# A change to a kernel

A Trainium2 kernel in raw Bass. Each change is traced through the code before it is run; then its result is given, and at the end why.

## The inputs

From the reference program:

~~~python
kernel_name = 'mk_adaln_d1_jaxref_r8_c516b9'
~~~

The reference program's inputs, by name, type and shape:

~~~text
L0_attn_x: float32 [2, 512, 256]
L0_attn_in_proj_w: float32 [1288, 256]
L0_attn_conv_w: float32 [768, 1, 4]
L0_attn_conv_b: float32 [768]
L0_attn_A_log: float32 [8]
L0_attn_D: float32 [8]
L0_attn_dt_bias: float32 [8]
L0_attn_norm_w: float32 [512]
L0_attn_out_proj_w: float32 [256, 512]
L0_ffn_Wg: float32 [256, 8]
L0_ffn_W1: float32 [8, 256, 352]
L0_ffn_W3: float32 [8, 256, 352]
L0_ffn_W2: float32 [8, 352, 256]
L0_ffn_sw1: float32 [256, 352]
L0_ffn_sw3: float32 [256, 352]
L0_ffn_sw2: float32 [352, 256]
L0_c: float32 [2, 256]
L0_wmod: float32 [256, 1536]
~~~

## The kernel

This version passes the check below. Parts that the changes do not touch are left out, as marked.

~~~python
from contextlib import ExitStack
import concourse.bass as bass
from concourse import mybir
P = 128
D = 256
KD = D // P
NB = 2
L = 512
NT = NB * L // P
TB = L // P
DI = 512
MD = DI // P
NH = 8
HD = DI // NH
NS = 128
Q = 64
NQ = P // Q
TAPS = 4
MC = MD + 2
DPROJ = 2 * DI + 2 * NS + NH
NE = 8
EB = 4
CAP = NB * L // NE
HID = 352
JH = 3
HJ = [0, P, HID - P]
DUP = HJ[1] + P - HJ[2]
EPS = 1e-5
C_CW = 0
C_CB = C_CW + MC * TAPS
C_NW = C_CB + MC
C_D = C_NW + MD
C_AL = C_D + MD
C_DB = C_AL + NH
C_C = C_DB + NH
C_WG = C_C + KD * NB
NPACK = C_WG + KD * NE
SA, CA, GA, SB, CB, GB = range(6)
def build(nc, x, in_w, out_w, pack, wmod, w1, w3, w2, sw1, sw3, sw2, out):
    f32, f32r, bf16, i32 = mybir.dt.float32, mybir.dt.float32r, mybir.dt.bfloat16, mybir.dt.int32
    ALU, ACT, AX = mybir.AluOpType, mybir.ActivationFunctionType, mybir.AxisListType
    mod_rows = nc.dram_tensor("mod_rows", (NB, 4, D), f32, kind="Internal").ap()
    xd = nc.dram_tensor("xd", (NE * CAP + NB * L, D), f32, kind="Internal").ap()
    oe = nc.dram_tensor("oe", (NE * CAP, D), f32, kind="Internal").ap()
    with ExitStack() as ctx:
        def sb(name, shape, dt=f32):
            return ctx.enter_context(nc.sbuf_tensor(name, shape, dt))
        def sem(name):
            return ctx.enter_context(nc.semaphore(name))
        ident = sb("ident", [P, P])
# ... lines 51 to 56 left out
        ones_b = sb("ones_b", [P, P], bf16)
        neg_half = sb("neg_half", [P, NH])
        euler = sb("euler", [P, NT * NH])
        rank = sb("rank", [P, TB, NE])
        slot0 = sb("slot0", [P, TB, NE])
        spill = sb("spill", [P, NT])
        zero = sb("zero", [P, D])
        pk = sb("pk", [P, NPACK])
        xs = sb("xs", [P, NT, D])
        wm = sb("wm", [P, KD, 6 * D])
        shw1 = sb("shw1", [P, KD, HID])
        shw3 = sb("shw3", [P, KD, HID])
        shw2 = sb("shw2", [P, JH, D])
        ew1 = sb("ew1", [P, EB, KD, HID])
        ew3 = sb("ew3", [P, EB, KD, HID])
        ew2 = sb("ew2", [P, EB, JH, D])
        sc = sb("sc", [P, KD * NB])
        mcol = sb("mcol", [P, 2 * NB * KD])
        mrow = sb("mrow", [P, NB, 4, D])
        shw2g = sb("shw2g", [P, NB, JH, D])
        stats = sb("stats", [P, NT, 6])
        stats2 = sb("stats2", [P, 6])
        mv = sb("mv", [P, NT, 2])
        ve = sb("ve", [P, NT])
        rstd = sb("rstd", [P, NT])
        mv2 = sb("mv2", [P, NT, 2])
        ve2 = sb("ve2", [P, NT])
        rstd2 = sb("rstd2", [P, NT])
        xn = sb("xn", [P, NT, D])
        h2 = xn
        cent = sb("cent", [P, D])
        hT = sb("hT", [P, KD, NB * L])
        acc = sb("acc", [P, 3, L])
        xcT = sb("xcT", [P, MC, NB * L])
        zs = sb("zs", [P, MD, NB * L])
        NDT = NT * NH
# ... lines 93 to 117 left out
        cnts = sb("cnts", [P, NT, NE])
        cnt = sb("cnt", [P, NT])
        keep = sb("keep", [P, NT])
        flat = sb("flat", [P, NT])
        dlt = sb("dlt", [P, NT])
        dest = sb("dest", [P, NT], i32)
        src = sb("src", [P, NT], i32)
        ex = sb("ex", [P, NT, NE])
        es = sb("es", [P, NT])
        gate = sb("gate", [P, NT])
        sg = acc
        shact = wm_flat.rearrange("p (j n) -> p j n", j=JH)
        eact = sb("eact", [P, 2, HID])
        xg = zs[:, 0:2, :].rearrange("p m (e d) -> p (m e) d", d=D)
        oes = zs[:, 2:4, :].rearrange("p m (e d) -> p (m e) d", d=D)
        gath = xcT[:, 0:2, :].rearrange("p m (t d) -> p (m t) d", d=D)
        res = xcT[:, 2:4, :].rearrange("p m (t d) -> p (m t) d", d=D)
        with ExitStack() as mixer:
            def sb_mixer(name, shape):
                return mixer.enter_context(nc.sbuf_tensor(name, shape, f32))
            win = sb_mixer("win", [P, KD, DPROJ])
# ... lines 139 to 160 left out
        bank = [ctx.enter_context(nc.psum_tensor(f"bank{i}", [P, 512], f32))[:, :] for i in range(8)]
        SEG, ST, X, BG, YD, YOFF, YT, MISC = range(8)
# ... lines 163 to 171 left out
        g_ps = bank[BG][:, P:P + Q]
        h2T_ps = bank[BG][:, P + Q:P + Q + D]
        up_bank = [(0, 1), (5, 6)]
        down_bank = [3, 4]
        xdT_ps = bank[MISC][:, 0:KD * P]
        actT_ps = bank[X][:, 0:JH * P]
        sd_bank = [0, 1, 5, 6]
        s_pack, s_x = sem("pack_in"), [sem(f"x{t}_in") for t in range(NT)]
        s_wma, s_wmb = sem("wmod_a_in"), sem("wmod_b_in")
        s_winx, s_winz = sem("winx_in"), sem("winz_in")
        s_wo, s_shw, s_sh2 = sem("wo_in"), sem("shared_up_in"), sem("shared_down_in")
        s_ewu = [sem(f"expert{e}_up_in") for e in range(NE)]
        s_ewd = [sem(f"expert{e}_down_in") for e in range(NE)]
        s_rowout, s_rowin = sem("mod_rows_out"), sem("mod_rows_in")
        s_zeroed, s_scat, s_xg = sem("xd_zeroed"), sem("scattered"), [sem(f"slots{q}_in") for q in range(NE // 2)]
        s_oeout, s_gath, s_out = sem("expert_out"), [sem(f"gathered{t}") for t in range(NT)], sem("stored")
# ... lines 188 to 193 left out
        s_sq, s_h2T = sem("y_squared"), sem("h2T")
# ... lines 195 to 199 left out
        s_ve, s_xn, s_mcol, s_conv = sem("variance"), sem("x_normed"), sem("mod_cols"), sem("conv_done")
        s_nabs, s_dt, s_wog = sem("neg_abs"), sem("time_steps"), sem("wo_gated")
        s_m, s_xdt, s_gm = sem("m_matrix"), sem("x_dt"), sem("g_masked")
        s_yoffe, s_y, s_st = sem("yoff_scaled"), sem("y_sum"), sem("states")
        s_sqs, s_cent = sem("squares_summed"), sem("x_centred")
        s_ydx, s_rv, s_x1, s_ve2, s_h2 = sem("y_plus_dx"), sem("mean_square"), sem("x1"), sem("variance2"), sem("h2_rows")
        s_sh, s_oh, s_dest, s_gate = sem("logits_shifted"), sem("one_hot"), sem("slots"), sem("gates")
        s_pre = sem("shared_added")
        s_act, s_oes, s_fin = sem("up_act"), sem("expert_rows"), sem("final_rows")
        p_mc, p_mt, p_hT, p_dt, p_proj = sem("p_mod_cols"), sem("p_mod_rows"), sem("p_hT"), sem("p_dt"), sem("p_proj")
        p_small, p_xtok, p_bg, p_seg = sem("p_small"), sem("p_x_tokens"), sem("p_b_g"), sem("p_seg")
        p_yd, p_yoff, p_st, p_yT, p_ssq, p_out = sem("p_y_diag"), sem("p_y_off"), sem("p_state"), sem("p_yT"), sem("p_sum_squares"), sem("p_out")
        p_h2T, p_lg, p_pos = sem("p_h2T"), sem("p_logits"), sem("p_positions")
        p_actT = sem("p_act_T")
        p_up, p_xdT, p_dn, p_sd = sem("p_up"), sem("p_slots_T"), sem("p_down"), sem("p_shared_down")
        block = ctx.enter_context(nc.Block())
        def tok(c):
            return slice(c * P, (c + 1) * P)
        def seq(b):
            return slice(b * L, (b + 1) * L)
        def decays_before(c, q):
            return NQ * c + q + 1 - (c // TB + 1)
        PROJ = [0, 1, MC, 2, 3, MC + 1, 4, 5, MC + 2, MC + 3]
        NPROJ = MC + MD
        def place(b, q):
            return b * NPROJ + PROJ.index(q)
        UPS = [("shared", b, j) for b in range(NB) for j in range(JH)] + [("expert", e, 0) for e in range(NE)]
        NSH = NB * JH
        @block.sync
        def _(sp):
# ... lines 230 to 234 left out
            for t in range(TB):
                sp.dma_start(xs[:, t, :], xv[:, t, :]).then_inc(s_x[t], 16)
            sp.dma_start(win[:, :, DI:DPROJ], wiv[:, :, DI:DPROJ]).then_inc(s_winx, 16)
            for t in range(TB, NT):
                sp.dma_start(xs[:, t, :], xv[:, t, :]).then_inc(s_x[t], 16)
            sp.dma_start(wm[:, :, 2 * D:6 * D], wmv[:, :, 2 * D:6 * D]).then_inc(s_wmb, 16)
            sp.dma_start(win[:, :, 0:DI], wiv[:, :, 0:DI]).then_inc(s_winz, 16)
# ... lines 242 to 246 left out
            sp.wait_ge(s_rowout, 16)
            sp.dma_start(mrow[:, :, :, :].rearrange("p b a d -> p (b a d)"),
                         mod_rows.rearrange("b q d -> (b q d)").partition_broadcast(P)).then_inc(s_rowin, 16)
            sp.dma_start(shw2[:, 0:2, :], sw2[0:2 * P, :].rearrange("(j p) n -> p j n", p=P)).then_inc(s_sh2, 16)
            sp.dma_start(shw2[DUP:P, 2, :], sw2[2 * P:HID, :]).then_inc(s_sh2, 16)
            sp.wait_ge(s_const, 1)
            for e in range(NE):
                sp.dma_start(xd[e * CAP:(e + 1) * CAP, :], zero[:, :]).then_inc(s_zeroed, 16)
            sp.wait_ge(s_pad, 1)
            def load_up(e):
                q = e % EB
                if e >= EB:
                    sp.wait_ge(s_wr, 2 * (e - EB + 1))
                sp.dma_start(ew1[:, q, :, :], w1[e].rearrange("(k p) n -> p k n", p=P)).then_inc(s_ewu[e], 16)
                sp.dma_start(ew3[:, q, :, :], w3[e].rearrange("(k p) n -> p k n", p=P)).then_inc(s_ewu[e], 16)
            def load_down(e):
                q = e % EB
                if e >= EB:
                    sp.wait_ge(s_w2, e - EB + 1)
                sp.dma_start(ew2[:, q, 0:2, :], w2[e, 0:2 * P, :].rearrange("(j p) n -> p j n", p=P)).then_inc(s_ewd[e], 16)
                sp.dma_start(ew2[DUP:P, q, 2, :], w2[e, 2 * P:HID, :]).then_inc(s_ewd[e], 16)
            for e in range(EB):
                load_up(e)
                load_down(e)
            sp.wait_ge(s_scat, 16 * NT)
            for q in range(NE // 2):
                sp.dma_start(xg[:, 2 * q:2 * q + 2, :],
                             xd[2 * q * CAP:(2 * q + 2) * CAP, :].rearrange("(e p) d -> p e d", p=P)).then_inc(s_xg[q], 16)
            load_up(EB)
            load_up(EB + 1)
            load_down(EB)
            load_down(EB + 1)
            load_up(EB + 2)
            load_up(EB + 3)
            for e in range(NE):
                if e in (1, 2):
                    load_down(EB + e + 1)
                sp.wait_ge(s_oes, e + 1)
                sp.dma_start(oe[e * CAP:(e + 1) * CAP, :], oes[:, e, :]).then_inc(s_oeout, 16)
            ov = out.rearrange("b (t p) d -> (b t) p d", p=P)
            for t in range(NT):
                sp.wait_ge(s_fin, t + 1)
                sp.dma_start(ov[t], res[:, t, :]).then_inc(s_out, 16)
            sp.wait_ge(s_out, 16 * NT)
        @block.gpsimd
        def _(pool):
            chained = [0]
            def then_wait(ins):
                chained[0] += 1
                ins.then_inc(s_pc, 1)
                pool.wait_ge(s_pc, chained[0])
            pool.memset(zero[:, :], 0.0)
            pool.memset(neg_half[:, :], -0.5)
            pool.memset(euler[:, :], 2.718281828459045)
            pool.memset(ones_b[:, :], 1.0)
            pool.memset(ones[:, :], 1.0)
            pool.memset(half[:, :, :], 1.0)
            then_wait(pool.memset(ident[:, :], 0.0))
# ... lines 305 to 318 left out
            pool.affine_select(out=half[:, :, :], in_=half[:, :, :], compare_op=ALU.is_ge, fill=0.0, base=Q - 1,
                               pattern=[[Q, NQ], [0, P]], channel_multiplier=-1)
            then_wait(pool.affine_select(out=le2v, in_=le2v, compare_op=ALU.is_ge, fill=0.0, base=0,
                                         pattern=[[-Q, NQ], [0, Q]], channel_multiplier=1))
            pool.tensor_tensor(le[:, :], le2[:, 0:Q], le2[:, Q:P], ALU.add)
# ... lines 324 to 327 left out
            pool.iota(spill[:, :], pattern=[[P, NT]], base=NE * CAP, channel_multiplier=1,
                      allow_small_or_imprecise_dtypes=True).then_inc(s_const, 1)
            for b in range(NB):
                pool.wait_ge(s_ve, b + 1)
# ... lines 332 to 352 left out
            def masked_a(c):
                if c >= 2:
                    pool.wait_ge(p_seg, c - 1)
                pool.tensor_tensor(al[:, c % 2, :, :], le[:, :].unsqueeze(1).to_broadcast([P, NH, Q]),
                                   a[:, c, :].unsqueeze(2).to_broadcast([P, NH, Q]), ALU.mult).then_inc(s_al, 1)
            def rest_decay(c):
                pool.wait_ge(s_xdt, c + 1)
                pool.wait_ge(s_dec, c // TB + 1)
                if c >= 2:
                    pool.wait_ge(p_st, NQ * (c - 1))
                pool.tensor_tensor(xdd[:, c % 2, :].rearrange("p (h d) -> p h d", h=NH),
                                   xdt[:, c % 2, :].rearrange("p (h d) -> p h d", h=NH),
                                   dec[:, c // TB, 1, c % TB, :].unsqueeze(2).to_broadcast([P, NH, HD]),
                                   ALU.mult).then_inc(s_xdd, 1)
# ... lines 367 to 375 left out
            def gated(c):
                pool.wait_ge(s_ydx, c + 1)
                pool.wait_ge(s_zs, MD * (c // TB + 1))
                if c >= 2:
                    pool.wait_ge(p_out, c - 1)
                pool.tensor_tensor(yg[:, c % 2, :, :], ydx[:, c % 2, :, :], zs[:, :, tok(c)], ALU.mult).then_inc(s_yg, 1)
            pool.wait_ge(s_dt, 1)
            masked_a(0)
# ... lines 384 to 391 left out
            def rrms(c):
                pool.wait_ge(s_rv, c + 1)
                pool.tensor_tensor(rr[:, c:c + 1], rv[:, c:c + 1], neg_half[:, 0:1], ALU.pow).then_inc(s_rr, 1)
            def norm2(c):
                pool.wait_ge(s_ve2, c + 1)
                pool.tensor_tensor(rstd2[:, c:c + 1], ve2[:, c:c + 1], neg_half[:, 0:1], ALU.pow).then_inc(s_rstd2, 1)
            def scatter(b):
                pool.wait_ge(s_dest, b + 1)
                pool.wait_ge(s_zeroed, 16 * NE)
                for t in range(b * TB, (b + 1) * TB):
                    pool.indirect_dma_start(out=xd, out_offset=bass.IndirectOffsetOnAxis(ap=dest[:, t:t + 1], axis=0),
                                            in_=h2[:, t, :], in_offset=None).then_inc(s_scat, 16)
            rest_decay(0)
            rest_decay(1)
            for c in range(NT):
                decayed_state(c, 1)
                if c + 1 < NT:
                    if c == 0:
# ... lines 410 to 428 left out
            norm2(NT - 1)
            def down_weights_rest(e):
                pool.wait_ge(s_w2h, e + 1)
                pool.tensor_tensor(w2r[:, e % 2, :, :], ew2[:, e % EB, :, :], w2h[:, e % 2, :, :],
                                   ALU.subtract).then_inc(s_w2, 1)
            scatter(0)
            scatter(1)
            for e in range(NE):
                down_weights_rest(e)
            pool.wait_ge(s_oeout, 16 * NE)
            for t in range(NT):
                pool.indirect_dma_start(out=gath[:, t, :], out_offset=None, in_=oe,
                                        in_offset=bass.IndirectOffsetOnAxis(ap=src[:, t:t + 1], axis=0)).then_inc(s_gath[t], 16)
        @block.scalar
        def _(act):
            act.wait_ge(s_pack, 16)
            act.activation(sc[:, :], pk[:, C_C:C_C + KD * NB], ACT.Silu).then_inc(s_sc, 1)
            act.wait_ge(s_mcol, 1)
            def hT_out(b):
# ... lines 448 to 462 left out
            def conv_silu(i):
                b, m = divmod(i, MC)
                act.wait_ge(s_conv, i + 1)
                act.activation(xcT[:, m, seq(b)], acc[:, i % 3, :], ACT.Silu).then_inc(s_xc, 1)
            def z_silu(b, m):
                n = place(b, MC + m)
                act.wait_ge(p_proj, n + 1)
                act.activation(zs[:, m, seq(b)], bank[proj_bank[n % 4]], ACT.Silu).then_inc(s_zs, 1)
            hT_out(0)
            for b in range(NB):
# ... lines 473 to 490 left out
            def decays(b):
                act.wait_ge(p_small, b + 1)
                act.activation(dec[:, b, :, :, :].rearrange("p q t h -> p (q t h)"), small_ps, ACT.Exp).then_inc(s_dec, 1)
            def decay_matrix(c):
                act.wait_ge(p_seg, c + 1)
                if c >= 2:
                    act.wait_ge(p_yd, c - 1)
                act.activation(lm[:, c % 2, :, :].rearrange("p h l -> p (h l)"),
                               bank[SEG], ACT.Exp).then_inc(s_l, 1)
            def b_tokens(c):
                act.wait_ge(p_bg, c + 1)
                if c >= 2:
                    act.wait_ge(p_st, NQ * (c - 1))
                act.activation(btok[:, c % 2, :], b_ps, ACT.Copy).then_inc(s_btok, 1)
            def heads_scaled(out, ps, scale):
                for h in range(NH):
                    cols = slice(h * HD, (h + 1) * HD)
                    ins = act.activation(out[:, cols], ps[:, cols], ACT.Copy, scale=scale[:, h:h + 1])
                return ins
            def y_off(c):
                act.wait_ge(p_yoff, c + 1)
                if c >= 1:
                    act.wait_ge(s_y, c)
                heads_scaled(yoff, bank[YOFF], dec[:, c // TB, 0, c % TB, :]).then_inc(s_yoffe, 1)
# ... lines 515 to 520 left out
            def h2T_out(t):
                act.wait_ge(p_h2T, t + 1)
                act.activation(h2T[:, :, tok(t)], h2T_ps.rearrange("p (k n) -> p k n", k=KD), ACT.Copy).then_inc(s_h2T, 1)
            def up_silu(u):
                kind, e, j = UPS[u]
                act.wait_ge(p_up, u + 1)
                if u >= 2:
                    act.wait_ge(s_act, u - 1)
                n = L if kind == "shared" else HID
                act.activation(sg[:, u % 2, 0:n], bank[up_bank[u % 2][0]][:, 0:n], ACT.Silu).then_inc(s_sg, 1)
            def up_weights_high(e):
# ... lines 532 to 536 left out
                for high, w in ((w1h, ew1), (w3h, ew3)):
                    act.activation(high[:, e % 2, :, :].rearrange("p k n -> p (k n)"),
                                   w[:, e % EB, :, :].rearrange("p k n -> p (k n)"), ACT.Copy).then_inc(s_wh, 1)
            def down_weights_high(e):
                act.wait_ge(s_ewd[e], 32)
# ... lines 542 to 544 left out
                act.activation(w2h[:, e % 2, :, :].rearrange("p j n -> p (j n)"),
                               ew2[:, e % EB, :, :].rearrange("p j n -> p (j n)"), ACT.Copy).then_inc(s_w2h, 1)
            def slots_high(e):
                act.wait_ge(p_xdT, e + 1)
                if e >= 2:
                    act.wait_ge(p_up, NSH + e - 1)
                act.activation(xdh[:, e % 2, :, :].rearrange("p k n -> p (k n)"), xdT_ps, ACT.Copy).then_inc(s_xdh, 1)
            def act_high(e):
                act.wait_ge(p_actT, e + 1)
                if e >= 2:
                    act.wait_ge(p_dn, e - 1)
                act.activation(acth[:, e % 2, :, :].rearrange("p j n -> p (j n)"), actT_ps, ACT.Copy).then_inc(s_ah, 1)
# ... lines 557 to 597 left out
        def _(dve):
            vec = nc.vector
            chained = [0]
            def then_wait(ins):
                chained[0] += 1
                ins.then_inc(s_vc, 1)
                dve.wait_ge(s_vc, chained[0])
# ... lines 605 to 657 left out
            dtf = dt[:, :, :].rearrange("p t h -> p (t h)")
            then_wait(vec.scalar_tensor_tensor(dtf, pp[:, :], 2.0, v[:, :], ALU.mult, ALU.add))
            dve.wait_ge(s_expa, 1)
            vec.scalar_tensor_tensor(a[:, :, :], dt[:, :, :], -1.0, expa[:, :].unsqueeze(1).to_broadcast([P, NT, NH]),
# ... lines 662 to 664 left out
            def gated_out_weights(b):
                dve.wait_ge(s_rowin, 16)
                dve.wait_ge(s_wo, 16)
                for m in range(MD):
                    vec.scalar_tensor_tensor(wog[:, b, m, :], wo[:, m, :], pk[:, C_NW + m:C_NW + m + 1],
                                             mrow[:, b, 0, :], ALU.mult, ALU.mult).then_inc(s_wog, 1)
            def x_dt(c):
                dve.wait_ge(p_xtok, c + 1)
                if c >= 2:
                    dve.wait_ge(p_yd, c - 1)
                    dve.wait_ge(s_xdd, c - 1)
                vec.tensor_tensor(xdt[:, c % 2, :].rearrange("p (h d) -> p h d", h=NH),
                                  bank[X].rearrange("p (h d) -> p h d", h=NH),
                                  dt[:, c, :].unsqueeze(2).to_broadcast([P, NH, HD]), ALU.mult).then_inc(s_xdt, 1)
            def g_masked(c):
                dve.wait_ge(s_btok, c + 1)
                vec.tensor_tensor(gm[:, c % 2, :], g_ps, le[:, :], ALU.mult).then_inc(s_gm, 1)
            def m_matrix(c):
                dve.wait_ge(s_l, c + 1)
                dve.wait_ge(s_gm, c + 1)
                vec.tensor_tensor(lm[:, c % 2, :, :], lm[:, c % 2, :, :],
                                  gm[:, c % 2, :].unsqueeze(1).to_broadcast([P, NH, Q]), ALU.mult).then_inc(s_m, 1)
            def y_sum(c):
                dve.wait_ge(s_yoffe, c + 1)
                dve.wait_ge(p_yd, c + 1)
                if c >= 2:
                    dve.wait_ge(p_yT, c - 1)
                vec.tensor_tensor(y[:, c % 2, :], yoff, bank[YD], ALU.add).then_inc(s_y, 1)
            def state(c, q):
                dve.wait_ge(p_st, NQ * c + q + 1)
# ... lines 695 to 699 left out
                dve.wait_ge(s_sdec, decays_before(c, q))
                vec.tensor_tensor(st[:, c % 2, q, :], stdec[:, q, :], bank[ST], ALU.add).then_inc(s_st, 1)
            def y_plus_dx(c):
                dve.wait_ge(p_yT, c + 1)
# ... lines 704 to 709 left out
            def squares_summed(t):
                dve.wait_ge(s_sq, t + 1)
                if t >= 2:
                    dve.wait_ge(p_ssq, t - 1)
                vec.tensor_reduce(sqs[:, t % 2, :], sq[:, t % 2, :, :].rearrange("p m n -> p n m"),
                                  AX.X, ALU.add).then_inc(s_sqs, 1)
            def mean_square(t):
                dve.wait_ge(p_ssq, t + 1)
                vec.tensor_scalar(rv[:, t:t + 1], ssq_ps[:, t:t + 1], 1.0 / DI, EPS, ALU.mult, ALU.add).then_inc(s_rv, 1)
            def x1_stats(t):
                dve.wait_ge(s_rr, t + 1)
                vec.scalar_tensor_tensor(xs[:, t, :], out_ps, rr[:, t:t + 1], xs[:, t, :],
                                         ALU.mult, ALU.add).then_inc(s_x1, 1)
                dve.wait_ge(s_x1, t + 1)
                then_wait(vec.bn_stats(stats2[:, :], xs[:, t, :]))
                then_wait(vec.bn_aggr(mv2[:, t, :], stats2[:, :]))
                vec.tensor_scalar(ve2[:, t:t + 1], mv2[:, t, 1:2], EPS, None, ALU.add).then_inc(s_ve2, 1)
                vec.scalar_tensor_tensor(cent[:, :], xs[:, t, :], mv2[:, t, 0:1], mrow[:, t // TB, CB - GA, :],
                                         ALU.subtract, ALU.mult).then_inc(s_cent, 1)
            def h2_rows(t):
                dve.wait_ge(s_cent, t + 1)
                dve.wait_ge(s_rstd2, t + 1)
                vec.scalar_tensor_tensor(h2[:, t, :], cent[:, :], rstd2[:, t:t + 1], mrow[:, t // TB, SB - GA, :],
                                         ALU.mult, ALU.add).then_inc(s_h2, 1)
            def route(b):
                ts, n = slice(b * TB, (b + 1) * TB), [P, TB, NE]
                lg = lg_ps.rearrange("p (t e) -> p t e", e=NE)[:, ts, :]
                dve.wait_ge(p_lg, (b + 1) * TB)
                if b == 0:
                    dve.wait_ge(s_h2T, TB + 1)
                then_wait(vec.tensor_reduce(mx[:, ts], lg, AX.X, ALU.max))
                ins = vec.tensor_tensor(sh[:, ts, :], lg, mx[:, ts].unsqueeze(2).to_broadcast(n), ALU.subtract)
                ins.then_inc(s_sh, 1)
                dve.wait_ge(s_sh, b + 1)
                then_wait(vec.scalar_tensor_tensor(cand[:, ts, :], sh[:, ts, :], 0.0, rank[:, :, :], ALU.is_ge, ALU.mult))
                then_wait(vec.tensor_reduce(best[:, ts], cand[:, ts, :], AX.X, ALU.max))
                then_wait(vec.tensor_tensor(oh[:, ts, :], cand[:, ts, :], best[:, ts].unsqueeze(2).to_broadcast(n), ALU.is_equal))
                for t in range(b * TB, (b + 1) * TB):
                    if t == 0:
# ... lines 749 to 751 left out
                    if t % TB < TB - 1:
                        then_wait(ins)
                ins.then_inc(s_oh, 1)
                then_wait(vec.tensor_tensor(offs[:, ts, :], oh[:, ts, :], slot0[:, :, :], ALU.mult))
                then_wait(vec.tensor_reduce(off[:, ts], offs[:, ts, :], AX.X, ALU.add))
            def slots(b):
                ts = slice(b * TB, (b + 1) * TB)
                dve.wait_ge(p_pos, b + 1)
                then_wait(vec.tensor_tensor(cnts[:, ts, :], pos_ps.rearrange("p (t e) -> p t e", e=NE)[:, ts, :],
                                            oh[:, ts, :], ALU.mult))
                then_wait(vec.tensor_reduce(cnt[:, ts], cnts[:, ts, :], AX.X, ALU.add))
                vec.tensor_scalar(keep[:, ts], cnt[:, ts], float(CAP), None, ALU.is_le)
                then_wait(vec.tensor_tensor(flat[:, ts], cnt[:, ts], off[:, ts], ALU.add))
                then_wait(vec.tensor_tensor(dlt[:, ts], flat[:, ts], spill[:, ts], ALU.subtract))
                then_wait(vec.tensor_tensor(dlt[:, ts], dlt[:, ts], keep[:, ts], ALU.mult))
                vec.tensor_tensor(src[:, ts], flat[:, ts], keep[:, ts], ALU.mult)
                vec.tensor_tensor(dest[:, ts], dlt[:, ts], spill[:, ts], ALU.add).then_inc(s_dest, 1)
            dve.wait_ge(s_const, 1)
            x_dt(0)
            g_masked(0)
            x_dt(1)
            g_masked(1)
# ... lines 774 to 794 left out
            def up_act(u):
                kind, e, j = UPS[u]
                dve.wait_ge(s_sg, u + 1)
                g, w = bank[up_bank[u % 2][1]], sg[:, u % 2, :]
                if kind == "shared":
                    vec.tensor_tensor(shact[:, j, seq(e)], w, g, ALU.mult).then_inc(s_act, 1)
                else:
                    if e >= 2:
                        dve.wait_ge(p_actT, e - 1)
                    vec.tensor_tensor(eact[:, e % 2, :], w[:, 0:HID], g[:, 0:HID], ALU.mult).then_inc(s_act, 1)
            squares_summed(NT - 2)
            y_plus_dx(NT - 1)
# ... lines 807 to 819 left out
            def up_weights_rest(e):
                for i, (rest, high, w) in enumerate(((w1r, w1h, ew1), (w3r, w3h, ew3))):
                    dve.wait_ge(s_wh, 2 * e + i + 1)
                    vec.tensor_tensor(rest[:, e % 2, :, :], w[:, e % EB, :, :], high[:, e % 2, :, :],
                                      ALU.subtract).then_inc(s_wr, 1)
            def slots_rest(e):
                dve.wait_ge(s_xdh, e + 1)
                vec.tensor_tensor(xdr[:, e % 2, :, :].rearrange("p k n -> p (k n)"), xdT_ps,
                                  xdh[:, e % 2, :, :].rearrange("p k n -> p (k n)"), ALU.subtract).then_inc(s_xdr, 1)
            def act_rest(e):
                dve.wait_ge(s_ah, e + 1)
                vec.tensor_tensor(actr[:, e % 2, :, :].rearrange("p j n -> p (j n)"), actT_ps,
                                  acth[:, e % 2, :, :].rearrange("p j n -> p (j n)"), ALU.subtract).then_inc(s_ar, 1)
            def expert_rows(e):
                dve.wait_ge(p_dn, e + 1)
                vec.tensor_copy(oes[:, e, :], bank[down_bank[e % 2]][:, 0:D]).then_inc(s_oes, 1)
            for u in range(2, NSH):
                up_act(u)
                if u < 4:
                    up_weights_rest(u - 2)
            slots_rest(0)
            for e in range(NE):
                if e + 1 < NE:
                    slots_rest(e + 1)
                up_act(NSH + e)
                if e >= 1:
                    act_rest(e - 1)
                if e >= 2:
                    expert_rows(e - 2)
                if e + 2 < NE:
                    up_weights_rest(e + 2)
            act_rest(NE - 1)
            expert_rows(NE - 2)
            expert_rows(NE - 1)
            def shared_added(t):
                dve.wait_ge(p_sd, t + 1)
                vec.tensor_tensor(res[:, t, :], xs[:, t, :], bank[sd_bank[t % 4]][:, 0:D], ALU.add).then_inc(s_pre, 1)
            for t in range(2):
                shared_added(t)
            dve.wait_ge(s_ex, 1)
            then_wait(vec.tensor_reduce(es[:, :], ex[:, :, :], AX.X, ALU.add))
            then_wait(vec.reciprocal(gate[:, :], es[:, :]))
            then_wait(vec.tensor_tensor(gate[:, :], gate[:, :], keep[:, :], ALU.mult))
            shared_added(2)
            for t in range(NT):
                dve.wait_ge(s_gath[t], 16)
                then_wait(vec.scalar_tensor_tensor(gath[:, t, :], gath[:, t, :], gate[:, t:t + 1],
                                                   mrow[:, t // TB, GB - GA, :], ALU.mult, ALU.mult))
                dve.wait_ge(s_pre, t + 1)
                vec.tensor_tensor(res[:, t, :], res[:, t, :], gath[:, t, :], ALU.add).then_inc(s_fin, 1)
                if t + 3 < NT:
                    shared_added(t + 3)
        @block.tensor
        def _(pe):
            mm = pe.matmul
            pe.wait_ge(s_sc, 1)
            def transposed_x(b):
                for i in range(TB):
# ... lines 878 to 931 left out
            def small(b):
                if b == 0:
                    pe.wait_ge(s_dt, 1)
                    pe.wait_ge(s_mraw, 2)
                else:
                    pe.wait_ge(s_ydx, TB - 2)
                n = TB * NH
                rhs = a[:, b * TB:(b + 1) * TB, :].rearrange("p t h -> p (t h)")
                for q, lhs in enumerate((le2[:, :], gt2[:, :], half[:, 0, :], half[:, 1, :])):
                    ins = mm(small_ps[:, q * n:(q + 1) * n], lhs, rhs, start=True, stop=True)
                ins.then_inc(p_small, 1)
            def prep(c):
# ... lines 944 to 955 left out
                if c >= 5:
                    pe.wait_ge(s_h2T, c - 4)
                pe.transpose(b_ps, xcT[:, MD, tok(c)], ident[:, :])
                for q in range(NQ):
# ... lines 960 to 965 left out
                mm(bank[SEG], gt2[:, :], al[:, c % 2, :, :].rearrange("p h l -> p (h l)"),
                   start=True, stop=True).then_inc(p_seg, 1)
            def state_sum(c, q):
                pe.wait_ge(s_btok, c + 1)
# ... lines 970 to 972 left out
                rows = slice(q * Q, (q + 1) * Q)
                mm(bank[ST], btok[rows, c % 2, :], xdd[rows, c % 2, :], start=True, stop=True).then_inc(p_st, 1)
            def off_diagonal(c):
                if c == 0:
# ... lines 977 to 1014 left out
            def sum_squares(c):
                pe.wait_ge(s_sqs, c + 1)
                if c >= 1:
                    pe.wait_ge(s_x1, c)
                mm(ssq_ps[:, c:c + 1], sqs[:, c % 2, :], ones[:, 0:1], start=True, stop=True).then_inc(p_ssq, 1)
            def h2_transposed(t):
                pe.wait_ge(s_h2, t + 1)
                pe.wait_ge(s_gm, min(t + 5, NT))
                if t >= 1:
                    pe.wait_ge(s_h2T, t)
                if t > TB:
                    pe.wait_ge(s_sh, 1)
                for k in range(KD):
                    ins = pe.transpose(h2T_ps[:, k * P:(k + 1) * P], h2[:, t, k * P:(k + 1) * P], ident[:, :])
                ins.then_inc(p_h2T, 1)
            def logits(t):
                pe.wait_ge(s_h2T, t + 1)
                pe.wait_ge(s_gm, min(t + 6, NT))
                if t >= TB:
                    pe.wait_ge(s_sh, 1)
                for k in range(KD):
                    ins = mm(lg_ps[:, t * NE:(t + 1) * NE], h2T[:, k, tok(t)], pk[:, C_WG + k * NE:C_WG + (k + 1) * NE],
                             start=(k == 0), stop=(k == KD - 1))
                ins.then_inc(p_lg, 1)
            def positions(b):
                pe.wait_ge(s_oh, b + 1)
                pe.wait_ge(s_y, NT)
                if b == 1:
                    pe.wait_ge(s_dest, 1)
                n = TB * NE
                ps = pos_ps[:, b * n:(b + 1) * n]
                ts = slice(b * TB, (b + 1) * TB)
                mm(ps, le_b[:, :], oh[:, ts, :].rearrange("p t e -> p (t e)"), start=True, stop=False)
                mm(ps, ones_b[:, :], pre[:, ts, :].rearrange("p t e -> p (t e)"), start=False, stop=True).then_inc(p_pos, 1)
            def up_shared(u, q):
                _, b, j = UPS[u]
                if q == 0:
                    if u == 0:
                        pe.wait_ge(s_shw, 32)
                        pe.wait_ge(s_l, NT)
                        pe.wait_ge(s_st, NQ * NT)
                    if u == 1:
                        pe.wait_ge(s_yoffe, NT)
                        pe.wait_ge(s_ydx, NT)
                    if u >= 2:
                        pe.wait_ge(s_act, u - 1)
                    pe.wait_ge(s_h2T, TB * (b + 1))
                w = (shw1, shw3)[q]
                for k in range(KD):
                    ins = mm(bank[up_bank[u % 2][q]], w[:, k, HJ[j]:HJ[j] + P], h2T[:, k, seq(b)],
                             start=(k == 0), stop=(k == KD - 1))
                if q:
                    ins.then_inc(p_up, 1)
            def slots_transposed(e):
                pe.wait_ge(s_xg[e // 2], 16)
                if e >= 1:
                    pe.wait_ge(s_xdr, e)
                for k in range(KD):
                    ins = pe.transpose(xdT_ps[:, k * P:(k + 1) * P], xg[:, e, k * P:(k + 1) * P], ident[:, :])
                ins.then_inc(p_xdT, 1)
            def up_expert(e, q):
                u, r = NSH + e, e % 2
                if q == 0:
                    pe.wait_ge(s_xdr, e + 1)
                    pe.wait_ge(s_act, u - 1)
                pe.wait_ge(s_wr, 2 * e + q + 1)
                high, rest = ((w1h, w1r), (w3h, w3r))[q]
                ps = bank[up_bank[u % 2][q]][:, 0:HID]
                for k in range(KD):
                    mm(ps, xdh[:, r, k, :], high[:, r, k, :], start=(k == 0), stop=False)
                    mm(ps, xdh[:, r, k, :], rest[:, r, k, :], start=False, stop=False)
                    ins = mm(ps, xdr[:, r, k, :], high[:, r, k, :], start=False, stop=(k == KD - 1))
                if q:
                    ins.then_inc(p_up, 1)
            def act_transposed(e):
                pe.wait_ge(s_act, NSH + e + 1)
                if e >= 1:
                    pe.wait_ge(s_ar, e)
                for j in range(JH):
                    ins = pe.transpose(actT_ps[:, j * P:(j + 1) * P], eact[:, e % 2, HJ[j]:HJ[j] + P], ident[:, :])
                ins.then_inc(p_actT, 1)
            def down_expert(e):
                r = e % 2
                pe.wait_ge(s_ar, e + 1)
                pe.wait_ge(s_w2, e + 1)
                if e >= 2:
                    pe.wait_ge(s_oes, e - 1)
                ps = bank[down_bank[e % 2]][:, 0:D]
                for j in range(JH):
                    mm(ps, acth[:, r, j, :], w2h[:, r, j, :], start=(j == 0), stop=False)
                    mm(ps, acth[:, r, j, :], w2r[:, r, j, :], start=False, stop=False)
                    ins = mm(ps, actr[:, r, j, :], w2h[:, r, j, :], start=False, stop=(j == JH - 1))
                ins.then_inc(p_dn, 1)
            def down_shared(t):
                pe.wait_ge(s_shg, NB)
                pe.wait_ge(s_act, len(UPS))
                if t >= 4:
                    pe.wait_ge(s_pre, t - 3)
                for j in range(JH):
                    ins = mm(bank[sd_bank[t % 4]][:, 0:D], shact[:, j, tok(t)], shw2g[:, t // TB, j, :],
                             start=(j == 0), stop=(j == JH - 1))
                ins.then_inc(p_sd, 1)
            small(0)
            project(NB - 1, PROJ[-1])
            prep(0)
            prep(1)
# ... lines 1121 to 1153 left out
            up_shared(1, 1)
            logits(NT - 2)
            h2_transposed(NT - 1)
            up_shared(2, 0)
            logits(NT - 1)
            up_shared(2, 1)
            up_shared(3, 0)
            positions(1)
            up_shared(3, 1)
            for u in range(4, NSH):
                for q in range(2):
                    up_shared(u, q)
            slots_transposed(0)
            for e in range(NE):
                up_expert(e, 0)
                if e + 1 < NE:
                    slots_transposed(e + 1)
                up_expert(e, 1)
                if e >= 1:
                    act_transposed(e - 1)
                if e >= 2:
                    down_expert(e - 2)
            act_transposed(NE - 1)
            down_expert(NE - 2)
            down_shared(0)
            down_expert(NE - 1)
            for t in range(1, NT):
                down_shared(t)
def kernel(L0_attn_x, L0_attn_in_proj_w, L0_attn_conv_w, L0_attn_conv_b, L0_attn_A_log, L0_attn_D,
           L0_attn_dt_bias, L0_attn_norm_w, L0_attn_out_proj_w, L0_ffn_Wg, L0_ffn_W1, L0_ffn_W3,
           L0_ffn_W2, L0_ffn_sw1, L0_ffn_sw3, L0_ffn_sw2, L0_c, L0_wmod):
    import numpy as np
    import concourse.bacc as bacc
    from concourse.bass_utils import run_bass_kernel_spmd
    def blocks(m):
        m = np.asarray(m)
        m = m.reshape(-1, P, int(np.prod(m.shape[1:])) if m.ndim > 1 else 1)
        return m.transpose(1, 0, 2).reshape(P, -1)
    pack = np.concatenate([
        blocks(L0_attn_conv_w), blocks(L0_attn_conv_b), blocks(L0_attn_norm_w),
        blocks(np.repeat(np.asarray(L0_attn_D), HD)),
        np.broadcast_to(np.asarray(L0_attn_A_log), (P, NH)), np.broadcast_to(np.asarray(L0_attn_dt_bias), (P, NH)),
        blocks(np.asarray(L0_c).T), blocks(L0_ffn_Wg)], axis=1)
    ins = {
        "x": L0_attn_x, "in_w": np.asarray(L0_attn_in_proj_w).T, "out_w": np.asarray(L0_attn_out_proj_w).T,
        "pack": pack, "wmod": L0_wmod, "w1": L0_ffn_W1, "w3": L0_ffn_W3, "w2": L0_ffn_W2,
        "sw1": L0_ffn_sw1, "sw3": L0_ffn_sw3, "sw2": L0_ffn_sw2,
    }
    nc = bacc.Bacc("TRN2", target_bir_lowering=False, num_devices=1)
    arrays, aps = {}, {}
    for name, value in ins.items():
        value = np.ascontiguousarray(value)
        arrays[f"in_{name}"] = value
        aps[name] = nc.dram_tensor(f"in_{name}", value.shape, mybir.dt.from_np(value.dtype), kind="ExternalInput").ap()
    aps["out"] = nc.dram_tensor("out_x", (NB, L, D), mybir.dt.float32, kind="ExternalOutput").ap()
    build(nc, **aps)
    return run_bass_kernel_spmd(nc, [arrays], core_ids=[0]).results[0]["out_x"]
~~~

## The check

Each version is built for the chip and then run in the instruction-level simulator with its race detector on. The run must end, and the outputs must be finite and agree with the reference within bounds. A version can fail by a data race, a semaphore race, a deadlock, NaN or inf, wrong values, a read of memory that it has not written, or a refusal by the build. The simulator fills memory that was never written with NaN and refuses most reads of bytes that still belong to an earlier tile.

## Change 1, to the kernel above

~~~diff
--- before.py
+++ after.py
@@ -40,8 +40,8 @@
     f32, f32r, bf16, i32 = mybir.dt.float32, mybir.dt.float32r, mybir.dt.bfloat16, mybir.dt.int32
     ALU, ACT, AX = mybir.AluOpType, mybir.ActivationFunctionType, mybir.AxisListType
     mod_rows = nc.dram_tensor("mod_rows", (NB, 4, D), f32, kind="Internal").ap()
-    xd = nc.dram_tensor("xd", (NE * CAP + NB * L, D), f32, kind="Internal").ap()
-    oe = nc.dram_tensor("oe", (NE * CAP, D), f32, kind="Internal").ap()
+    xd = nc.dram_tensor("xd", (NE * CAP + NB * L, D + 1), f32, kind="Internal").ap()
+    oe = nc.dram_tensor("oe", (NB * L + P, D), f32, kind="Internal").ap()
     with ExitStack() as ctx:
         def sb(name, shape, dt=f32):
             return ctx.enter_context(nc.sbuf_tensor(name, shape, dt))
@@ -60,7 +60,7 @@
         rank = sb("rank", [P, TB, NE])
         slot0 = sb("slot0", [P, TB, NE])
         spill = sb("spill", [P, NT])
-        zero = sb("zero", [P, D])
+        zero = sb("zero", [P, D + 1])
         pk = sb("pk", [P, NPACK])
         xs = sb("xs", [P, NT, D])
         wm = sb("wm", [P, KD, 6 * D])
@@ -82,7 +82,8 @@
         mv2 = sb("mv2", [P, NT, 2])
         ve2 = sb("ve2", [P, NT])
         rstd2 = sb("rstd2", [P, NT])
-        xn = sb("xn", [P, NT, D])
+        xn_id = sb("xn_id", [P, NT, D + 1])
+        xn = xn_id[:, :, 0:D]
         h2 = xn
         cent = sb("cent", [P, D])
         hT = sb("hT", [P, KD, NB * L])
@@ -121,15 +122,16 @@
         flat = sb("flat", [P, NT])
         dlt = sb("dlt", [P, NT])
         dest = sb("dest", [P, NT], i32)
-        src = sb("src", [P, NT], i32)
+        slot_tok = sb("slot_tok", [P, NE], i32)
         ex = sb("ex", [P, NT, NE])
         es = sb("es", [P, NT])
         gate = sb("gate", [P, NT])
         sg = acc
         shact = wm_flat.rearrange("p (j n) -> p j n", j=JH)
         eact = sb("eact", [P, 2, HID])
-        xg = zs[:, 0:2, :].rearrange("p m (e d) -> p (m e) d", d=D)
-        oes = zs[:, 2:4, :].rearrange("p m (e d) -> p (m e) d", d=D)
+        xg_id = zs[:, :, :].rearrange("p m n -> p (m n)")[:, 0:NE * (D + 1)].rearrange("p (e d) -> p e d", e=NE)
+        xg = xg_id[:, :, 0:D]
+        oes = xcT[:, 4:6, :].rearrange("p m (e d) -> p (m e) d", d=D)
         gath = xcT[:, 0:2, :].rearrange("p m (t d) -> p (m t) d", d=D)
         res = xcT[:, 2:4, :].rearrange("p m (t d) -> p (m t) d", d=D)
         with ExitStack() as mixer:
@@ -175,7 +177,8 @@
         down_bank = [3, 4]
         xdT_ps = bank[MISC][:, 0:KD * P]
         actT_ps = bank[X][:, 0:JH * P]
-        sd_bank = [0, 1, 5, 6]
+        EARLY = 2
+        sd_bank = [3, 4, 0, 1, 5, 6, 0, 1]
         s_pack, s_x = sem("pack_in"), [sem(f"x{t}_in") for t in range(NT)]
         s_wma, s_wmb = sem("wmod_a_in"), sem("wmod_b_in")
         s_winx, s_winz = sem("winx_in"), sem("winz_in")
@@ -203,8 +206,8 @@
         s_yoffe, s_y, s_st = sem("yoff_scaled"), sem("y_sum"), sem("states")
         s_sqs, s_cent = sem("squares_summed"), sem("x_centred")
         s_ydx, s_rv, s_x1, s_ve2, s_h2 = sem("y_plus_dx"), sem("mean_square"), sem("x1"), sem("variance2"), sem("h2_rows")
-        s_sh, s_oh, s_dest, s_gate = sem("logits_shifted"), sem("one_hot"), sem("slots"), sem("gates")
-        s_pre = sem("shared_added")
+        s_sh, s_oh, s_dest = sem("logits_shifted"), sem("one_hot"), sem("slots")
+        s_pre, s_gated = sem("shared_added"), sem("rows_gated")
         s_act, s_oes, s_fin = sem("up_act"), sem("expert_rows"), sem("final_rows")
         p_mc, p_mt, p_hT, p_dt, p_proj = sem("p_mod_cols"), sem("p_mod_rows"), sem("p_hT"), sem("p_dt"), sem("p_proj")
         p_small, p_xtok, p_bg, p_seg = sem("p_small"), sem("p_x_tokens"), sem("p_b_g"), sem("p_seg")
@@ -252,6 +255,8 @@
             sp.wait_ge(s_const, 1)
             for e in range(NE):
                 sp.dma_start(xd[e * CAP:(e + 1) * CAP, :], zero[:, :]).then_inc(s_zeroed, 16)
+            for t in range(NT):
+                sp.dma_start(oe[t * P:(t + 1) * P, :], zero[:, 0:D]).then_inc(s_zeroed, 16)
             sp.wait_ge(s_pad, 1)
             def load_up(e):
                 q = e % EB
@@ -270,7 +275,7 @@
                 load_down(e)
             sp.wait_ge(s_scat, 16 * NT)
             for q in range(NE // 2):
-                sp.dma_start(xg[:, 2 * q:2 * q + 2, :],
+                sp.dma_start(xg_id[:, 2 * q:2 * q + 2, :],
                              xd[2 * q * CAP:(2 * q + 2) * CAP, :].rearrange("(e p) d -> p e d", p=P)).then_inc(s_xg[q], 16)
             load_up(EB)
             load_up(EB + 1)
@@ -278,11 +283,11 @@
             load_down(EB + 1)
             load_up(EB + 2)
             load_up(EB + 3)
-            for e in range(NE):
-                if e in (1, 2):
-                    load_down(EB + e + 1)
-                sp.wait_ge(s_oes, e + 1)
-                sp.dma_start(oe[e * CAP:(e + 1) * CAP, :], oes[:, e, :]).then_inc(s_oeout, 16)
+            load_down(EB + 2)
+            load_down(EB + 3)
+            sp.wait_ge(s_oeout, 16 * NE)
+            for t in range(NT):
+                sp.dma_start(gath[:, t, :], oe[t * P:(t + 1) * P, :]).then_inc(s_gath[t], 16)
             ov = out.rearrange("b (t p) d -> (b t) p d", p=P)
             for t in range(NT):
                 sp.wait_ge(s_fin, t + 1)
@@ -295,7 +300,11 @@
                 chained[0] += 1
                 ins.then_inc(s_pc, 1)
                 pool.wait_ge(s_pc, chained[0])
-            pool.memset(zero[:, :], 0.0)
+            pool.memset(zero[:, 0:D], 0.0)
+            pool.iota(zero[:, D:D + 1], pattern=[[1, 1]], base=NB * L, channel_multiplier=1,
+                      allow_small_or_imprecise_dtypes=True)
+            pool.iota(xn_id[:, :, D], pattern=[[P, NT]], base=0, channel_multiplier=1,
+                      allow_small_or_imprecise_dtypes=True)
             pool.memset(neg_half[:, :], -0.5)
             pool.memset(euler[:, :], 2.718281828459045)
             pool.memset(ones_b[:, :], 1.0)
@@ -397,10 +406,10 @@
                 pool.tensor_tensor(rstd2[:, c:c + 1], ve2[:, c:c + 1], neg_half[:, 0:1], ALU.pow).then_inc(s_rstd2, 1)
             def scatter(b):
                 pool.wait_ge(s_dest, b + 1)
-                pool.wait_ge(s_zeroed, 16 * NE)
+                pool.wait_ge(s_zeroed, 16 * (NE + NT))
                 for t in range(b * TB, (b + 1) * TB):
                     pool.indirect_dma_start(out=xd, out_offset=bass.IndirectOffsetOnAxis(ap=dest[:, t:t + 1], axis=0),
-                                            in_=h2[:, t, :], in_offset=None).then_inc(s_scat, 16)
+                                            in_=xn_id[:, t, :], in_offset=None).then_inc(s_scat, 16)
             rest_decay(0)
             rest_decay(1)
             for c in range(NT):
@@ -433,12 +442,14 @@
                                    ALU.subtract).then_inc(s_w2, 1)
             scatter(0)
             scatter(1)
+            down_weights_rest(0)
+            down_weights_rest(1)
             for e in range(NE):
-                down_weights_rest(e)
-            pool.wait_ge(s_oeout, 16 * NE)
-            for t in range(NT):
-                pool.indirect_dma_start(out=gath[:, t, :], out_offset=None, in_=oe,
-                                        in_offset=bass.IndirectOffsetOnAxis(ap=src[:, t:t + 1], axis=0)).then_inc(s_gath[t], 16)
+                if e + 2 < NE:
+                    down_weights_rest(e + 2)
+                pool.wait_ge(s_oes, e + 1)
+                pool.indirect_dma_start(out=oe, out_offset=bass.IndirectOffsetOnAxis(ap=slot_tok[:, e:e + 1], axis=0),
+                                        in_=oes[:, e, :], in_offset=None).then_inc(s_oeout, 16)
         @block.scalar
         def _(act):
             act.wait_ge(s_pack, 16)
@@ -764,7 +775,6 @@
                 then_wait(vec.tensor_tensor(flat[:, ts], cnt[:, ts], off[:, ts], ALU.add))
                 then_wait(vec.tensor_tensor(dlt[:, ts], flat[:, ts], spill[:, ts], ALU.subtract))
                 then_wait(vec.tensor_tensor(dlt[:, ts], dlt[:, ts], keep[:, ts], ALU.mult))
-                vec.tensor_tensor(src[:, ts], flat[:, ts], keep[:, ts], ALU.mult)
                 vec.tensor_tensor(dest[:, ts], dlt[:, ts], spill[:, ts], ALU.add).then_inc(s_dest, 1)
             dve.wait_ge(s_const, 1)
             x_dt(0)
@@ -833,10 +843,15 @@
             def expert_rows(e):
                 dve.wait_ge(p_dn, e + 1)
                 vec.tensor_copy(oes[:, e, :], bank[down_bank[e % 2]][:, 0:D]).then_inc(s_oes, 1)
+            def shared_added(t):
+                dve.wait_ge(p_sd, t + 1)
+                vec.tensor_tensor(res[:, t, :], xs[:, t, :], bank[sd_bank[t]][:, 0:D], ALU.add).then_inc(s_pre, 1)
             for u in range(2, NSH):
                 up_act(u)
                 if u < 4:
                     up_weights_rest(u - 2)
+            for t in range(EARLY):
+                shared_added(t)
             slots_rest(0)
             for e in range(NE):
                 if e + 1 < NE:
@@ -844,6 +859,10 @@
                 up_act(NSH + e)
                 if e >= 1:
                     act_rest(e - 1)
+                if e == 1:
+                    for q in range(NE // 2):
+                        dve.wait_ge(s_xg[q], 16)
+                    vec.tensor_copy(slot_tok[:, :], xg_id[:, :, D])
                 if e >= 2:
                     expert_rows(e - 2)
                 if e + 2 < NE:
@@ -851,24 +870,25 @@
             act_rest(NE - 1)
             expert_rows(NE - 2)
             expert_rows(NE - 1)
-            def shared_added(t):
-                dve.wait_ge(p_sd, t + 1)
-                vec.tensor_tensor(res[:, t, :], xs[:, t, :], bank[sd_bank[t % 4]][:, 0:D], ALU.add).then_inc(s_pre, 1)
-            for t in range(2):
-                shared_added(t)
             dve.wait_ge(s_ex, 1)
             then_wait(vec.tensor_reduce(es[:, :], ex[:, :, :], AX.X, ALU.add))
             then_wait(vec.reciprocal(gate[:, :], es[:, :]))
             then_wait(vec.tensor_tensor(gate[:, :], gate[:, :], keep[:, :], ALU.mult))
-            shared_added(2)
+            for t in range(EARLY, NT - 2):
+                shared_added(t)
+            def gated_rows(t):
+                dve.wait_ge(s_gath[t], 16)
+                vec.scalar_tensor_tensor(gath[:, t, :], gath[:, t, :], gate[:, t:t + 1],
+                                         mrow[:, t // TB, GB - GA, :], ALU.mult, ALU.mult).then_inc(s_gated, 1)
+            gated_rows(0)
             for t in range(NT):
-                dve.wait_ge(s_gath[t], 16)
-                then_wait(vec.scalar_tensor_tensor(gath[:, t, :], gath[:, t, :], gate[:, t:t + 1],
-                                                   mrow[:, t // TB, GB - GA, :], ALU.mult, ALU.mult))
+                if t + 1 < NT:
+                    gated_rows(t + 1)
+                dve.wait_ge(s_gated, t + 1)
                 dve.wait_ge(s_pre, t + 1)
                 vec.tensor_tensor(res[:, t, :], res[:, t, :], gath[:, t, :], ALU.add).then_inc(s_fin, 1)
-                if t + 3 < NT:
-                    shared_added(t + 3)
+                if t < 2:
+                    shared_added(NT - 2 + t)
         @block.tensor
         def _(pe):
             mm = pe.matmul
@@ -1097,7 +1117,9 @@
                 r = e % 2
                 pe.wait_ge(s_ar, e + 1)
                 pe.wait_ge(s_w2, e + 1)
-                if e >= 2:
+                if e < EARLY:
+                    pe.wait_ge(s_pre, e + 1)
+                else:
                     pe.wait_ge(s_oes, e - 1)
                 ps = bank[down_bank[e % 2]][:, 0:D]
                 for j in range(JH):
@@ -1107,11 +1129,17 @@
                 ins.then_inc(p_dn, 1)
             def down_shared(t):
                 pe.wait_ge(s_shg, NB)
-                pe.wait_ge(s_act, len(UPS))
-                if t >= 4:
+                if t < EARLY:
+                    pe.wait_ge(s_h2T, NT)
+                    pe.wait_ge(s_sh, NB)
+                    pe.wait_ge(s_dest, NB)
+                    pe.wait_ge(s_act, JH)
+                else:
+                    pe.wait_ge(s_act, len(UPS))
+                if t >= EARLY + 4:
                     pe.wait_ge(s_pre, t - 3)
                 for j in range(JH):
-                    ins = mm(bank[sd_bank[t % 4]][:, 0:D], shact[:, j, tok(t)], shw2g[:, t // TB, j, :],
+                    ins = mm(bank[sd_bank[t]][:, 0:D], shact[:, j, tok(t)], shw2g[:, t // TB, j, :],
                              start=(j == 0), stop=(j == JH - 1))
                 ins.then_inc(p_sd, 1)
             small(0)
@@ -1157,12 +1185,14 @@
             up_shared(2, 0)
             logits(NT - 1)
             up_shared(2, 1)
+            positions(1)
             up_shared(3, 0)
-            positions(1)
             up_shared(3, 1)
             for u in range(4, NSH):
                 for q in range(2):
                     up_shared(u, q)
+            for t in range(EARLY):
+                down_shared(t)
             slots_transposed(0)
             for e in range(NE):
                 up_expert(e, 0)
@@ -1175,9 +1205,8 @@
                     down_expert(e - 2)
             act_transposed(NE - 1)
             down_expert(NE - 2)
-            down_shared(0)
             down_expert(NE - 1)
-            for t in range(1, NT):
+            for t in range(EARLY, NT):
                 down_shared(t)
 def kernel(L0_attn_x, L0_attn_in_proj_w, L0_attn_conv_w, L0_attn_conv_b, L0_attn_A_log, L0_attn_D,
            L0_attn_dt_bias, L0_attn_norm_w, L0_attn_out_proj_w, L0_ffn_Wg, L0_ffn_W1, L0_ffn_W3,
~~~

### Trace

**Step 1. Hunks in order.**
- `xd` rows go from D to D+1 = 257 floats. `oe` goes from 1024 to 1152 rows.
- `zero` gains a column. `xn` becomes a view of `xn_id` [P, 8, 257].
- `src` gives way to `slot_tok` [P, 8] i32. `xg_id` covers `zs` elements 0..2055. `oes` moves to `xcT[:, 4:6, :]`.
- `EARLY = 2`; `sd_bank = [3, 4, 0, 1, 5, 6, 0, 1]`. `s_gated` is new, `s_gate` is gone.
- SP zeroes `oe`, loads 257-wide slots, no longer stores expert rows, and loads `gath` directly.
- Pool writes two iota columns, scatters 257-wide rows, and scatters expert rows into `oe` by `slot_tok`.
- DVE moves `shared_added` (two early), makes `slot_tok`, and pipelines the tail with `gated_rows`.
- PE: new waits in `down_expert` and `down_shared`; `positions(1)` and two `down_shared` calls move earlier.

**Step 2. Who writes the ids?** `pool.iota(xn_id[:, :, D], pattern=[[P, NT]], ...)` gives 128t+p, the token number. The zero column gives 1024+p. Columns 0..255 of `zero` still get the memset. SP reads `zero` after `s_const`, which a later Pool iota increments. Each Q7 core takes instructions in order, and completion needs all eight cores, so both parts of `zero` are written by then. The `xn_id` column is finished long before the scatter for the same reason. Values up to 1151 are exact in fp32. No gap here.

**Step 3. Do the shapes of the first scatter fit?** `in_=xn_id[:, t, :]` is [128, 257] and an `xd` row is 257. `dest` is a slot 0..1023 or a spill row 1024+token, at most 2047 of 2048 rows. All eight zeroing DMAs for `xd` and eight for `oe` add 16 each: 256, and Pool waits for `16 * (NE + NT)` = 256. Zeroing therefore precedes both scatters.

**Step 4. Slot load.** `xg_id` is 8·257 = 2056 of 4096 floats of `zs`. It spills into eight elements of `zs` m=2, which previously belonged to `oes`, now elsewhere. The last `zs` reader is Pool's `gated`, whose last `s_yg` count comes back to Pool through the wait for `s_dest` 2 in `scatter(1)`; SP waits `s_scat` 128. Transposes read `xg[:, e, k*P:...]` at start e·1028 bytes, a multiple of 4, which is the alignment the Trainium skill asks of fp32 operands.

**Step 5. Is `oes` in live memory?** `xcT` has MC = 6 blocks; 4 and 5 hold B and C, 2048 floats = 8·256. The printed B reader is the transpose in `prep`; `off_diagonal` is partly left out. `expert_rows(0)` waits `p_dn` 1, after all that PE work in program order. `res` at blocks 2 and 3 is now written earlier, but after `p_sd`, later on PE than `prep`; `y_plus_dx` is covered by `p_sd` too, since PE waits `s_ydx` 8 in `up_shared(1, 0)`. Clear as far as printed.

**Step 6. Is `slot_tok` ready?** The copy at e == 1 waits all four `s_xg`, which SP issues before any weight reload wait, so DVE cannot stall SP there. The copy carries no increment. Pool first reads `slot_tok` after `s_oes >= 1`, incremented by `expert_rows(0)` at e == 2, a later DVE instruction. DVE is strict FIFO and the next operation starts after the pipe empties, so that increment covers the copy.

**Step 7. Early shared down.** `down_shared(0)` writes bank 3 and `down_shared(1)` bank 4. Bank 3 holds `h2T_ps`, read by ACT: `pe.wait_ge(s_h2T, NT)` closes it. Logit and position reads end at `s_sh` 2 and `s_dest` 2. `s_act >= 3` covers u = 0, 1, 2, all of b = 0; tokens 0..255 lie there. `s_shg` is produced in left-out lines; the printed later queue parts contain no producer, so it does not come after the experts on DVE or Pool.
Then `shared_added(0)` and `(1)` raise `s_pre` to 2. `down_expert(0)` waits 1, `down_expert(1)` waits 2, `down_expert(2)` waits `s_oes` 1. Bank reuse closes.

**Step 8. Later shared banks.** t = 2..5 use 0, 1, 5, 6 after `s_act` 14, when every up result is read. t = 6 reuses bank 0 and waits `s_pre` 3, which is `shared_added(2)`; t = 7 reuses bank 1 and waits 4. DVE does t = 2..5 without needing 6, then 6 and 7 inside the first two tail trips. The trip t = 6 waits `s_pre` 7, already issued at trip 0. No cycle.

**Step 9. Does `positions(1)` starve anything?** It needs `s_oh` 2, hence `logits(7)`, issued just before `up_shared(2, 1)`. Moving it before `up_shared(3, 0)` takes PE's own wait for `s_act` 2 from in front of it. The deciding DVE lines are partly left out, but `up_act(2)` is printed after them and its `up_shared(2, 1)` precedes `positions(1)`.

**Step 10. Pool and SP cycles.** Pool runs rests 0 and 1, then rest(2), waits `s_oes` 1, scatters; then rest(3), `s_oes` 2; the last trips only wait 7 and 8. `down_expert(2)` needs `s_w2` 3, issued before Pool's first `s_oes` wait. `down_expert(3)` needs rest(3), behind `s_oes` 1, and itself waits `s_oes` 2. SP's `load_down(6)` and `(7)` need `s_w2` 3 and 4, both reachable without the `gath` loads. No cycle is visible; `down_weights_high` is partly left out.

**Step 11. Do expert scatters collide?** Kept tokens have one slot, so rows 0..1023 are written by at most one expert. Unfilled slots carry 1024+p: unique within a DMA, but two underfilled experts both target row 1024+127, for example. Nothing makes Pool wait on `s_oeout` between experts, and the Trainium skill says DMAs through one queue are not ordered. The write order is thus open on spill rows. `gath` reads only rows 0..1023, so values do not depend on it. Each DMA does wait a new `s_oes`, which spaces them by an expert's work, but is not a completion wait. Whether this is reported turns on data-dependent addresses: the eight `xd` scatters name the whole tensor unordered too, though their rows are distinct. This remains open.

**Step 12. Tail.** SP waits `s_oeout` 128, then loads each `gath` block on its own semaphore. Dropped tokens read the zeroed rows, finite, times gate·keep = 0. `gated_rows(t)` is completed by `s_gated >= t+1`, its increments coming in order from DVE alone. `res` is guarded by `s_pre`.

**Step 13. Weighing.** Bounds, values, banks and waits close. SBUF growth is tens of bytes per partition. The riskiest access is the `oe` scatter: rows that matter are closed by `sp.wait_ge(s_oeout, 16 * NE)`, while unread spill rows may be written twice without order. A possible race report there is the only fault left; a pass is the more likely forecast.

Verdict before the run: it passes the check (chance of passing: 66 in 100).

### Result

The version failed with a data race.

~~~text
RaceCondition: Single-core race (core 0)
WRITE(oe) without proper synchronization with prior op WRITE(oe) that updates expert_out to 32, but this WRITE only waited on expert_out >= 0. Both are SDMA packets (numbered per (queue, engine) ring, over the whole run, in the order their producers registered them): prior is packet #9 on SWDGE queue 0 (qPoolDynamic) engine 15; current is packet #10 on SWDGE queue 0 (qPoolDynamic) engine 15: same ring (engine 15), but no packet from #9 up to (not including) #10 carries DMB or WB, and a bit on the later packet itself orders nothing before it. Remedy: DMB or WB on the earlier packet (or one betw [cut]
Prior Instruction I-402 :  PL DMACopy out=[dt.float32@oe_set:[[256, 1152], [1, 256]]] in=[dt.float32@xcT_set+4352:[[6144, 128], [1, 256]], dt.int32@slot_tok_set+1:[[8, 128], [1, 1]], R[Pool_last_index_400]] queue=qPoolDynamic mode=Copy oob_is_err=True cce_op=AluOpType.bypass single_packet=False ant_dge_precooked=False  update:S[expert_out]+=16
Current Instruction I-408 :  PL DMACopy out=[dt.float32@oe_set:[[256, 1152], [1, 256]]] in=[dt.float32@xcT_set+4608:[[6144, 128], [1, 256]], dt.int32@slot_tok_set+2:[[8, 128], [1, 1]], R[Pool_last_index_406]] queue=qPoolDynamic mode=Copy oob_is_err=True cce_op=AluOpType.bypass single_packet=False ant_dge_precooked=False  update:S[expert_out]+=16
~~~

## Trying a fix

Step 11 found it: I-402 (`slot_tok` column 1, `expert_out` to 32) and I-408 (column 2) both write `oe` spill rows, with no completion wait between. The message is cut after packets #9 and #10. Waiting on `s_oeout` before each later scatter supplies the order.

~~~diff
--- before.py
+++ after.py
@@ -449,4 +449,6 @@
                     down_weights_rest(e + 2)
                 pool.wait_ge(s_oes, e + 1)
+                if e >= 1:
+                    pool.wait_ge(s_oeout, 16 * e)
                 pool.indirect_dma_start(out=oe, out_offset=bass.IndirectOffsetOnAxis(ap=slot_tok[:, e:e + 1], axis=0),
                                         in_=oes[:, e, :], in_offset=None).then_inc(s_oeout, 16)
~~~

Before scatter e, all e earlier scatters have landed, so repeated spill rows are ordered for every pair. Counts 16 to 112 each cover every increment issued so far, and later increments come after the wait. The awaited DMAs are already issued, and `down_weights_rest(e + 2)` stays ahead of the wait, so no cycle arises. The remaining risk is a fault in the tail, which the first run may not have reached; passing is likely. Chance of passing: 88 in 100.

The patched version passed the check.

The run confirms that the wait on `s_oeout` removes the reported race, and no later fault showed in the tail; the patched version was not run on a chip. The message names the two scatters, not the rows: that they meet on spill rows follows from the ids in `zero`, and the lines that set `slot0` are left out. The patch cures the fault for the check. It gives up overlap between expert scatters, also where their rows differ. The repeated ids from `zero` remain: ids distinct per expert, with a longer `oe`, would also keep the writes apart.

## Why change 1 failed

The rule: one queue does not order a DMA's write behind an earlier DMA's write, so a write to the same bytes needs an order of its own, such as a wait on the earlier DMA's completion semaphore. Before the change none was needed: each store had its own block, `oe[e * CAP:(e + 1) * CAP, :]`.

On a chip no harm follows (not run): `gath` reads only rows 0 to 1023, and empty slots pass zeros through the experts, so both writes carry zeros.

On a chip. Only the checker objects to this; by the code and the pages no harm to the result on a chip follows (not run).

The trace in hindsight. Step 11 found the collision but left the report open, and step 13 turned that into a pass because the rows are unread. The check counts unordered writes to the same memory, read or not.

Step 11 also supplied the answer to its own doubt. The passing kernel's `xd` scatters are equally unordered and name the whole tensor, yet pass with distinct rows; that points to a checker that compares rows. Eight experts at `CAP` 128 hold exactly the 1024 tokens, so any dropped token leaves a slot empty elsewhere. Slots fill by count, so any two underfilled experts both leave their last slot empty and share row 1024+127.

Step 6 closed on the wrong ground: "the next operation starts after the pipe empties". The Trainium skill on VectorE says the DRAIN is not a data-visibility fence. What covers the `slot_tok` copy is that DVE is strict FIFO and `expert_rows(0)` is a later DVE compute instruction, whose `s_oes` increment comes at its completion and is waited for by Pool; the patched version keeps those lines and passes.

To carry over. When scatters to one DRAM tensor take row ids from data, list the ids that padding slots get in every scatter. If two unordered scatters can name the same row, forecast a race even when that row is never read.
